# A change to a kernel

A Trainium2 kernel in raw Bass. Each change is traced through the code before it is run; then its result is given, and at the end why.

## The inputs

From the reference program:

~~~python
kernel_name = 'mk_vit_tower_cls_d1_tok_img1024_r4_4e689e'
~~~

The reference program's inputs, by name, type and shape:

~~~text
x: float32 [128, 3, 168, 168]
cls_tok: float32 [1, 1, 256]
L0_tok_pixel_masks: float32 [4, 1, 168, 168]
L0_tok_conv_w: float32 [256, 3, 14, 14]
L0_tok_class_emb: float32 [256]
L0_tok_la_ln_q_g: float32 [256]
L0_tok_la_ln_q_b: float32 [256]
L0_tok_la_wq: float32 [256, 256]
L0_tok_la_ln_kv_g: float32 [256]
L0_tok_la_ln_kv_b: float32 [256]
L0_tok_la_wkv: float32 [256, 512]
L0_tok_la_proj_w: float32 [256, 256]
L0_tok_la_proj_b: float32 [256]
L0_tok_ga_ln_q_g: float32 [256]
L0_tok_ga_ln_q_b: float32 [256]
L0_tok_ga_wq: float32 [256, 256]
L0_tok_ga_ln_kv_g: float32 [256]
L0_tok_ga_ln_kv_b: float32 [256]
L0_tok_ga_wkv: float32 [256, 512]
L0_tok_ga_proj_w: float32 [256, 256]
L0_tok_ga_proj_b: float32 [256]
L0_tok_mod_w: float32 [256, 256]
L0_tok_mod_b: float32 [256]
L0_ffn_w_router: float32 [256, 16]
L0_ffn_w_fc: float32 [16, 256, 128]
L0_ffn_w_gate: float32 [16, 256, 128]
L0_ffn_w_proj: float32 [16, 128, 256]
~~~

## The kernel

This version passes the check below. Parts that the changes do not touch are left out, as marked.

~~~python
from contextlib import ExitStack
import concourse.bass as bass
from concourse import mybir
F32 = mybir.dt.float32
I32 = mybir.dt.int32
F32R = mybir.dt.float32r
ALU = mybir.AluOpType
ACT = mybir.ActivationFunctionType
AX_X = mybir.AxisListType.X
P = 128
EPS = 1e-5
IMGS, CH, IMG, PS, CS = 128, 3, 168, 14, 3
C = 256
HEADS, DH = 8, 32
SIDE = IMG // PS // CS
WIN = SIDE * SIDE
KEYS = CS * CS
PIX = CH * PS * PS
KFULL = PIX // P
KREST = PIX - KFULL * P
KPAD = -(-KREST // 16) * 16
GI = 8
NG = IMGS // GI
GW = GI * WIN
GT = GW * KEYS
BLKS = ((0, 44 * KEYS), (44 * KEYS, 42 * KEYS), (86 * KEYS, 42 * KEYS))
NB = len(BLKS)
NPR = 3 * (KFULL + 1)
CONV_C, CONV_D = 40, 21
TW = P // KEYS
TT = TW * KEYS
NTT = -(-GW // TW)
W0 = [min(TW * t, GW - TW) for t in range(NTT)]
TH = NTT * HEADS
QUADS = [range(i, min(i + 4, NTT)) for i in range(0, NTT, 4)]
SCALE = C ** -0.5
TOK = WIN + 2
TI = 7
R = TI * TOK
NT = -(-IMGS // TI)
LASTR = (IMGS - (NT - 1) * TI) * TOK
E, CAP, H = 16, 2, 128
TS = TI * CAP
SLOTS = NT * TS
ES = E * TS
EH = ES // 2
NEG = 1e30
COLS = ("la_ln_q_g", "la_ln_q_b", "la_ln_kv_g", "la_ln_kv_b", "la_proj_b",
        "ga_ln_q_g", "ga_ln_q_b", "ga_ln_kv_g", "ga_ln_kv_b", "class_emb")
def tower(nc, a, out):
    with ExitStack() as ctx:
        stack = ctx
        def sb(name, shape, dt=F32):
            return stack.enter_context(nc.sbuf_tensor(name, shape, dt))
        def sem(name):
            return ctx.enter_context(nc.semaphore(name))
        scratch = nc.dram_tensor("tower_rows", [IMGS * TOK, C], F32, kind="Internal").ap()
        scratch_img = scratch.rearrange("(b t) c -> b t c", t=TOK)
        ident = sb("ident", [P, P])
        mean_ones = sb("mean_ones", [P, P])
# ... lines 61 to 69 left out
        router = sb("router", [P, 2, E])
        col_vectors = sb("col_vectors", [P, len(COLS), 2])
        cols = {n: col_vectors[:, i, :] for i, n in enumerate(COLS)}
        KEPT_ROWS = ("mod_b", "class_emb", "ga_proj_b")
# ... lines 74 to 116 left out
        with ExitStack() as stack:
# ... lines 118 to 123 left out
            SETUP_ROWS = ("la_ln_kv_g", "ga_ln_kv_g")
# ... lines 125 to 137 left out
        h_rows = sb("h_rows", [P, NT, C])
        n_rows = sb("n_rows", [P, NT, C])
        logit = sb("logit", [P, NT, E])
        hot = sb("hot", [P, 2, NT, E])
        gt1 = sb("gt1", [P, NT, E])
        gt2 = sb("gt2", [P, NT, E])
        gt3 = sb("gt3", [P, NT, E])
        take = sb("take", [P, NT * E, CAP])
        give = sb("give", [P, NT * E, CAP])
        gcol = sb("gcol", [P, NT])
        stat6 = sb("stat6", [P, NT, 6])
        row_mv = sb("row_mv", [P, NT, 2])
        row_var = sb("row_var", [P, NT])
        s_slots = sb("s_slots", [P, 4, R])
        soft2 = sb("soft2", [P, 4, 3])
        nt_t = sb("nt_t", [P, 2, 2, R])
        disp = sb("disp", [P, 2, E, TI, CAP])
        comb = sb("comb", [P, 2, E, TI, CAP])
        comb_t = sb("comb_t", [P, 2, 2, R])
        o_rows = sb("o_rows", [P, 2, 2, C])
        hid = sb("hid", [P, 2, 2, SLOTS])
        y_rows = sb("y_rows", [P, 2, C])
        ps = ctx.enter_context(nc.psum_tensor("ps", [P, 8, 512], F32))
# ... lines 161 to 178 left out
        cls_exp, cls_moved, cls_gathered = sem("cls_exp"), sem("cls_moved"), sem("cls_gathered")
        ffn_in, pad_zero = sem("ffn_in"), sem("pad_zero")
        h_in = [sem(f"h_in_{i}") for i in range(3)]
        lot_known = sem("lot_known")
        rows_normal = sem("rows_normal")
        rows_turned, rows_moved = sem("rows_turned"), sem("rows_moved")
        sums_done, sums_masked, max_found = sem("sums_done"), sem("sums_masked"), sem("max_found")
        exped, inverted, weighted = sem("exped"), sem("inverted"), sem("weighted")
        mixed, added = sem("mixed"), sem("added")
        logits_done, logits_moved = sem("logits_done"), sem("logits_moved")
        p2v = sem("p2v")
        gate_exp, ranked = sem("gate_exp"), sem("ranked")
        disp_made, disp_done, disp_moved = sem("disp_made"), sem("disp_done"), sem("disp_moved")
# ... lines 192 to 197 left out
        def mpn(ap):
            return ap.rearrange("(m p) n -> p m n", p=P)
        LASTW = GW - W0[-2]
        CTX_FILLS = ((0, 0), (0, 1), (0, 2), (1, 0), (1, 1))
        NR = 11
        PF, PM, PT = 5, 5, 4
        AF, AM, AT = 5, 1, 4
        RED_HAT = 1 + 5 + NR + 1
        DF = RED_HAT + 2
        QUAD0 = 4 * 2 + 1
        SCORED = NTT + 2 * len(QUADS) + 5 + NR + 1
        SUBTRACTED = SCORED + 2
        SOFTMAXED = SUBTRACTED + 3
        SPREAD = SOFTMAXED + 2
        DM = SPREAD
        LOCAL, PATCHED = 1, 7
        DT = 8
        W_SPLIT = 4
        SQ_DONE = 4 + 2 * 5 + 2 + 2 + 3
        QHAT_DONE = SQ_DONE + 1 + NR + 3
        GQ_DONE = QHAT_DONE + HEADS
        SETUP_V = GQ_DONE + 2
        CLASS_V = SETUP_V + NR
        MASKS = 8 + 8 + 2 + E
        W_DMAS = 2 + 8 + len(KEPT_ROWS) + len(SETUP_ROWS) + 1
        LOTS = (range(0, 4), range(4, 11), range(11, NT))
        LN2_DONE = 2 * NT + len(LOTS) * (1 + NR) + 2 * NT + 1 + NR
        GATE_MAX = LN2_DONE + 2
        HOT_DONE = GATE_MAX + 4 + 5 + 1 + 5
        def cls_ctx_move(move, k, *args):
            move(ctxv[:, k // 2, :, 64 * (k % 2):64 * (k % 2) + 64].rearrange("p h (g b) -> p g h b", b=GI),
                 ps[:, 1 + k, :].rearrange("p (g h b) -> p g h b", g=NG // 2, h=HEADS), *args).then_inc(cls_moved, 1)
# ... lines 230 to 232 left out
        def _(sp):
            def load(g, j):
                c, n = BLKS[j]
                if not isinstance(g, int) or g >= 1:
                    sp.wait_ge(lo_made, g * NB - NB + j + 1)
                src = a["x"][g] if isinstance(g, int) else a["x"][bass.ds(g, 1)].rearrange("o k t -> (o k) t")
                sp.dma_start(x_raw[:, 0:KFULL, c:c + n],
                             src[0:KFULL * P, c:c + n].rearrange("(k p) t -> p k t", p=P)).then_inc(raw_in[j], 16)
                sp.dma_start(x_raw[0:KPAD, KFULL, c:c + n], src[KFULL * P:KFULL * P + KPAD, c:c + n])\
                    .then_inc(raw_in[j], 16)
            def store(g):
                sp.wait_ge(dve_tail, g * DT + PATCHED)
                sp.dma_start(scratch_img[bass.ds(g * GI, GI), 1:1 + WIN, :], patch[:, :]).then_inc(patch_out, 16)
            for j in range(NB):
                load(0, j)
            sp.dma_start(scratch_img[:, 0:1, :], a["cls_tok"].broadcast_to([IMGS, 1, C])).then_inc(patch_out, 16)
            for g in (1, 2, 3):
                for j in range(NB):
                    load(g, j)
            with sp.Fori(1, NG - 3) as g:
                store(g - 1)
                for j in range(NB):
                    load(g + 3, j)
            for g in range(NG - 3, NG + 1):
                store(g - 1)
                if g == NG - 1:
                    sp.wait_ge(conv_done, NG * 2 * NB)
                    sp.dma_start(w_gate[:, :, :, :], a["w_gate"].rearrange("e (m p) h -> p e m h", p=P))\
                        .then_inc(ffn_in, 16)
                    sp.dma_start(w_fc[:, :, :, :], a["w_fc"].rearrange("e (m p) h -> p e m h", p=P))\
                        .then_inc(ffn_in, 16)
                    sp.dma_start(w_proj[:, :, :], a["w_proj"].rearrange("e h c -> h e c")).then_inc(ffn_in, 16)
            sp.wait_ge(pre_v, CLASS_V + 9)
            sp.wait_ge(patch_out, 16 + 16 * NG)
            sp.dma_start(scratch_img[:, 1 + WIN, :], patch[:, :]).then_inc(cls_out, 16)
            sp.wait_ge(cls_out, 16)
            sp.wait_ge(pad_zero, 1)
            for i, lot in enumerate(LOTS):
                for t in lot:
                    n = R if t < NT - 1 else LASTR
                    sp.dma_start(h_rows[0:n, t, :], scratch[t * R:t * R + n, :]).then_inc(h_in[i], 16)
            for t in range(NT):
                sp.wait_ge(y_made, t + 1)
                n = R if t < NT - 1 else LASTR
                sp.dma_start(out[t * R:t * R + n, :], y_rows[0:n, t % 2, :]).then_inc(out_sem[t % 2], 16)
            sp.wait_ge(out_sem[0], 16 * ((NT + 1) // 2))
            sp.wait_ge(out_sem[1], 16 * (NT // 2))
        @block.gpsimd
        def _(pool):
            pool.memset(ident[:, :], 0.0).then_inc(masks_made, 1)
            pool.memset(mean_ones[:, :], 1.0 / C).then_inc(masks_made, 1)
            for m in (own_window, own_image, own_seq, same_seq):
                pool.memset(m[:, :], 1.0).then_inc(masks_made, 1)
            pool.memset(gq_block[:, :, :], 0.0).then_inc(masks_made, 1)
            n = 7
            pool.wait_ge(masks_made, n)
            pool.affine_select(out=ident[:, :], in_=ident[:, :], compare_op=ALU.not_equal, fill=1.0, base=0,
                               pattern=[[-1, P]], channel_multiplier=1).then_inc(masks_made, 1)
            n += 1
            for m, size, pat in ((own_window, KEYS, [[-KEYS, TW]]), (own_image, WIN, [[-WIN, GI]]),
                                 (own_seq, TOK, [[-TOK, TI]]), (same_seq, TOK, [[-TOK, TI], [0, TOK]])):
                up = [[-s, k] for s, k in pat]
                pool.affine_select(out=m[:, :], in_=m[:, :], compare_op=ALU.is_ge, fill=0.0, base=0,
                                   pattern=pat, channel_multiplier=1).then_inc(masks_made, 1)
                n += 1
                pool.wait_ge(masks_made, n)
                pool.affine_select(out=m[:, :], in_=m[:, :], compare_op=ALU.is_ge, fill=0.0, base=size - 1,
                                   pattern=up, channel_multiplier=-1).then_inc(masks_made, 1)
                n += 1
                pool.wait_ge(masks_made, n)
            pool.affine_select(out=earlier[:, :], in_=same_seq[:, :], compare_op=ALU.is_ge, fill=0.0, base=-1,
                               pattern=[[1, R]], channel_multiplier=-1).then_inc(masks_made, 1)
            pool.tensor_scalar(neg_mask[:, :], same_seq[:, :], -1.0, NEG, ALU.add, ALU.mult).then_inc(masks_made, 1)
            for e in range(E):
                pool.memset(rank_w[:, e:e + 1], float(E - e)).then_inc(masks_made, 1)
            n += 2 + E
            assert n == MASKS
            def split_lo(g, j):
                c, n = BLKS[j]
                pool.wait_ge(hi_made, g * NB + j + 1)
                pool.tensor_tensor(x_lo[:, 0:KFULL, c:c + n], x_raw[:, 0:KFULL, c:c + n],
                                   x_hi[:, 0:KFULL, c:c + n].bitcast(F32), ALU.subtract)
                pool.tensor_tensor(x_lo[0:KREST, KFULL, c:c + n], x_raw[0:KREST, KFULL, c:c + n],
                                   x_hi[0:KREST, KFULL, c:c + n].bitcast(F32), ALU.subtract).then_inc(lo_made, 1)
            for j in range(NB):
                split_lo(0, j)
            with pool.Fori(1, NG) as g:
                for j in range(NB):
                    split_lo(g, j)
            pool.wait_ge(pre_v, CLASS_V + 9)
            pool.memset(h_rows[:, NT - 1, :], 0.0).then_inc(pad_zero, 1)
            for i, lot in enumerate(LOTS):
                pool.wait_ge(lot_known, i + 1)
                for t in lot:
                    pool.tensor_scalar(n_rows[0:R, t, :], h_rows[0:R, t, :], row_mv[0:R, t, 0:1], gcol[0:R, t:t + 1],
                                       ALU.subtract, ALU.mult).then_inc(rows_normal, 1)
        @block.scalar
        def _(act):
            act.dma_start(w_conv[:, 0:KFULL, :], a["conv_w"][0:KFULL * P, :].rearrange("(k p) c -> p k c", p=P))\
# ... lines 332 to 341 left out
            def split_hi(g, j):
                c, n = BLKS[j]
                act.wait_ge(raw_in[j], g * 32 + 32)
                if not isinstance(g, int) or g >= 1:
                    act.wait_ge(conv_done, g * 2 * NB - 2 * NB + 2 * j + 2)
                act.activation(x_hi[:, 0:KFULL, c:c + n], x_raw[:, 0:KFULL, c:c + n], ACT.Copy)
                act.activation(x_hi[0:KREST, KFULL, c:c + n], x_raw[0:KREST, KFULL, c:c + n], ACT.Copy)\
                    .then_inc(hi_made, 1)
            def conv_move(g, slot, n):
                c, w = BLKS[n // 2]
                act.wait_ge(conv_done, g * 2 * NB + n + 1)
                act.activation(pe_t[:, slot, n % 2, c:c + w], ps[:, n % 2, 0:w], ACT.Copy).then_inc(conv_moved, 1)
            def front(g):
                act.wait_ge(pe_front, g * PF + 2)
                for m in range(2):
                    act.activation(red_hat_t[:, m, :], ps[:, 3, P * m:P * m + P], ACT.Identity,
                                   bias=cols["la_ln_q_b"][:, m:m + 1], scale=cols["la_ln_q_g"][:, m:m + 1])\
                        .then_inc(act_front, 1)
                act.wait_ge(pe_front, g * PF + 3)
                act.activation(q_t[:, :, :], ps[:, 2, 0:C], ACT.Copy).then_inc(act_front, 1)
            def front_keys(g):
                for i, j in enumerate((0, 2)):
                    act.wait_ge(pe_front, g * PF + 4 + i)
                    act.activation(qk[:, :, j:HEADS:4, :],
                                   ps[:, j, :].rearrange("p (m h w) -> p m h w", m=2, h=2), ACT.Copy)\
                        .then_inc(act_front, 1)
            def tail_a(g):
                act.wait_ge(pe_tail, g * PT + 2)
                for m in range(2):
                    act.activation(lo_part[:, m, :], ps[:, 7, P * m:P * m + P], ACT.Identity,
                                   bias=cols["la_proj_b"][:, m:m + 1]).then_inc(act_tail, 1)
            def tail_b(g):
                act.wait_ge(pe_tail, g * PT + 3)
                act.activation(lo_all[:, bass.ds(g, 1), :], ps[:, 6, C:2 * C], ACT.Copy).then_inc(group_kept, 1)
# ... lines 376 to 443 left out
            for m in range(2):
                act.activation(agg_t[:, m, :], ps[:, 5, P * m:P * m + P], ACT.Identity,
                               bias=gv_bias[:, m:m + 1]).then_inc(cls_gathered, 1)
            def rows_move(i, t):
                act.wait_ge(rows_turned, i * NT + t + 1)
                act.activation(nt_t[:, t % 2, :, :], ps[:, t % 2, 0:2 * R], ACT.Copy).then_inc(rows_moved, 1)
            rows_move(0, 0)
            rows_move(0, 1)
            for i in range(NT + 1):
                if i + 2 < NT:
                    rows_move(0, i + 2)
                if i < NT:
                    act.wait_ge(max_found, i + 1)
                    act.activation(s_slots[0:R, i % 4, :], s_slots[0:R, i % 4, :], ACT.Exp,
                                   bias=soft2[0:R, i % 4, 0:1], accum_out=soft2[0:R, i % 4, 1:2]).then_inc(exped, 1)
                if i >= 1:
                    t = i - 1
                    act.wait_ge(inverted, t + 1)
                    act.activation(s_slots[0:R, t % 4, :], s_slots[0:R, t % 4, :], ACT.Copy,
                                   scale=soft2[0:R, t % 4, 2:3]).then_inc(weighted, 1)
            for t in range(NT):
                rows_move(1, t)
            act.wait_ge(logits_done, NT)
            act.activation(logit[0:R, :, :], ps[0:R, 2, 0:NT * E], ACT.Copy).then_inc(logits_moved, 1)
            act.wait_ge(p2v, GATE_MAX)
            act.activation(gt1[0:R, :, :], gt1[0:R, :, :], ACT.Exp).then_inc(gate_exp, 1)
            for t in range(NT):
                act.wait_ge(disp_done, t + 1)
                for m in range(2):
                    act.activation(xb[:, m, t, :, :], ps[:, t % 2, ES * m:ES * m + ES], ACT.Copy)\
                        .then_inc(disp_moved, 1)
            def silu(e):
                act.wait_ge(up_done, e + 1)
                if e >= 2:
                    act.wait_ge(hid_done, e - 1)
                act.activation(hid[:, e % 2, 0, :], ps[:, 2 * (e % 2), 0:SLOTS], ACT.Silu).then_inc(silu_done, 1)
# ... lines 480 to 488 left out
            for t in range(NT):
                act.wait_ge(outs_turned, t + 1)
                if t >= 2:
                    act.wait_ge(y_done, t - 1)
                act.activation(o_rows[0:EH, t % 2, :, :], ps[0:EH, t % 2, :], ACT.Copy).then_inc(outs_moved, 1)
        @block.tensor
        def _(pe):
# ... lines 496 to 510 left out
                    for m in range(2):
                        last = pe.matmul(ps[:, 4, 2 * i + hc:2 * i + hc + 1], w[:, m, C + P * hc:C + P * hc + P],
                                         cols[bc][:, m:m + 1], start=(m == 0), stop=(m == 1))
            last.then_inc(pre, 1)
            for m in range(2):
                last = pe.matmul(ps[:, 5, 0:1], mean_ones[:, :], cols["class_emb"][:, m:m + 1],
                                 start=(m == 0), stop=(m == 1))
            last.then_inc(pre, 1)
            pe.wait_ge(pre_v, SQ_DONE)
            for m in range(2):
                last = pe.matmul(ps[:, 5, 1:2], mean_ones[:, :], small[:, 4 + m:5 + m], start=(m == 0), stop=(m == 1))
# ... lines 522 to 553 left out
            def turn_window_sums(g, slot):
                pe.wait_ge(red_made, g * 2 * NB + 2 * NB)
                if not isinstance(g, int) or g >= 1:
                    pe.wait_ge(tok_moved, g * (NTT // 2))
                for m in range(2):
                    last = pe.transpose(ps[:, 2, P * m:P * m + P], red_sum[:, slot, m, :], ident[:, :])
                last.then_inc(pe_front, 1)
            def turn_red_hat(g):
                pe.wait_ge(dve_front, g * DF + RED_HAT)
                for m in range(2):
                    last = pe.transpose(ps[:, 3, P * m:P * m + P], red_hat[:, P * m:P * m + P], ident[:, :])
                last.then_inc(pe_front, 1)
            def queries(g):
                pe.wait_ge(act_front, g * AF + 2)
                for hc in range(2):
                    for m in range(2):
                        last = pe.matmul(ps[:, 2, P * hc:P * hc + P], wq[:, m, P * hc:P * hc + P], red_hat_t[:, m, :],
                                         start=(m == 0), stop=(m == 1))
                last.then_inc(pe_front, 1)
# ... lines 573 to 596 left out
            def project(g):
                pe.wait_ge(act_tail, g * AT + 2)
                for m in range(2):
                    for hc in range(2):
                        last = pe.matmul(ps[:, 7, P * m:P * m + P], proj[:, hc, P * m:P * m + P], agg_t[:, hc, :],
                                         start=(hc == 0), stop=(hc == 1))
                last.then_inc(pe_tail, 1)
            def local_out(g):
                pe.wait_ge(dve_tail, g * DT + LOCAL)
                for m in range(2):
                    last = pe.transpose(ps[:, 6, C + P * m:C + P * m + P], lo_t[:, m, :], ident[:, :])
                last.then_inc(pe_tail, 1)
                for m in range(2):
                    pe.matmul(ps[:, 7, 0:C], lo_t[:, m, :], mod_w[:, m, :], start=(m == 0), stop=(m == 1))
                for m in range(2):
                    last = pe.matmul(ps[:, 7, C:C + HEADS], lo_t[:, m, :], gqk[:, m, :], start=(m == 0), stop=(m == 1))
                last.then_inc(pe_tail, 1)
            def body(g, slot, tail=True, nxt=True):
                at = 0
                def conv(n):
                    nonlocal at
                    if nxt:
                        conv_part(g + 1, at, n)
                        at += n
# ... lines 621 to 656 left out
                def weigh(dst, m, t, windows):
                    return pe.matmul(dst, tok[0:TT, t, P * m:P * m + P],
                                     spread[0:TT, HEADS * t:HEADS * t + HEADS, 0:windows], start=True, stop=True)
# ... lines 660 to 703 left out
            pe.wait_ge(pre_v, CLASS_V + 6)
            pe.transpose(ps[:, 0, P:2 * P], s_mat[:, 0:P], ident[:, :]).then_inc(pre, 1)
            pe.wait_ge(pre_v, CLASS_V + 8)
            pe.wait_ge(group_kept, NG)
# ... lines 708 to 725 left out
            for hc in range(2):
                last = pe.matmul(ps[:, 6, 0:C], agg_t[:, hc, :], gproj[:, hc, :], start=(hc == 0), stop=(hc == 1))
            last.then_inc(pre, 1)
            def turn_rows(i, t):
                pe.wait_ge(rows_normal, i * NT + t + 1)
                if i or t >= 2:
                    pe.wait_ge(rows_moved, i * NT + t - 1)
                for m in range(2):
                    last = pe.transpose(ps[:, t % 2, R * m:R * m + R], n_rows[0:R, t, P * m:P * m + P],
                                        ident[0:R, 0:R])
                last.then_inc(rows_turned, 1)
            def products(t):
                pe.wait_ge(rows_moved, t + 1)
                if t >= 2:
                    pe.wait_ge(sums_masked, t - 1)
                for m in range(2):
                    last = pe.matmul(ps[0:R, 2 + t % 2, 0:R], nt_t[:, t % 2, m, :], nt_t[:, t % 2, m, :],
                                     start=(m == 0), stop=(m == 1))
                last.then_inc(sums_done, 1)
            turn_rows(0, 0)
            turn_rows(0, 1)
            products(0)
            for i in range(NT + 1):
                if i + 2 < NT:
                    turn_rows(0, i + 2)
                if i + 1 < NT:
                    products(i + 1)
                if i >= 1:
                    t = i - 1
                    pe.wait_ge(weighted, t + 1)
                    if t >= 2:
                        pe.wait_ge(added, t - 1)
                    pe.matmul(ps[0:R, 4 + t % 2, 0:C], s_slots[0:R, t % 4, :], n_rows[0:R, t, :],
                              start=True, stop=True).then_inc(mixed, 1)
            turn_rows(1, 0)
            for t in range(NT):
                if t + 1 < NT:
                    turn_rows(1, t + 1)
                pe.wait_ge(rows_moved, NT + t + 1)
                for m in range(2):
                    last = pe.matmul(ps[0:R, 2, E * t:E * t + E], nt_t[:, t % 2, m, :], router[:, m, :],
                                     start=(m == 0), stop=(m == 1))
                last.then_inc(logits_done, 1)
            pe.wait_ge(p2v, HOT_DONE)
            pe.matmul(ps[0:R, 4, 0:NT * E], earlier[0:R, :], hot[0:R, 0, :, :], start=True, stop=True)
            pe.matmul(ps[0:R, 5, 0:NT * E], same_seq[0:R, :], hot[0:R, 0, :, :], start=True, stop=False)
            pe.matmul(ps[0:R, 5, 0:NT * E], earlier[0:R, :], hot[0:R, 1, :, :], start=False, stop=True)\
                .then_inc(ranked, 1)
            for t in range(NT):
                pe.wait_ge(disp_made, t + 1)
                if t >= 2:
                    pe.wait_ge(disp_moved, 2 * t - 2)
                for m in range(2):
# ... lines 779 to 832 left out
        def _(dve):
            def rsqrt(step, settled, v, y, n):
                p = v.shape[0]
                a, b = newton[0:p, 0, 0:n], newton[0:p, 1, 0:n]
                step(dve.tensor_scalar(a.bitcast(I32), v.bitcast(I32), 1, None, ALU.logical_shift_right))
                settled()
                step(dve.tensor_scalar(y.bitcast(I32), a.bitcast(I32), -1.0, float(0x5f3759df), ALU.mult, ALU.add))
                for _ in range(3):
                    settled()
                    step(dve.tensor_tensor(a, y, y, ALU.mult))
                    settled()
                    step(dve.scalar_tensor_tensor(out=b, in0=a, scalar=-0.5, in1=v, op0=ALU.mult, op1=ALU.mult))
                    settled()
                    step(dve.scalar_tensor_tensor(out=y, in0=b, scalar=1.5, in1=y, op0=ALU.add, op1=ALU.mult))
            made = 0
            def first(ins):
                nonlocal made
                made += 1
                ins.then_inc(pre_v, 1)
            def first_settled():
                dve.wait_ge(pre_v, made)
# ... lines 854 to 858 left out
            for kk, k0, k1 in ((P, 0, KFULL), (KREST, KFULL, KFULL + 1)):
                dve.tensor_tensor(w_lo[0:kk, k0:k1, :], w_conv[0:kk, k0:k1, :], w_hi[0:kk, k0:k1, :].bitcast(F32),
                                  ALU.subtract).then_inc(w_split, 1)
            for w, f, gn in ((wkv, wv_fold, "la_ln_kv_g"), (gwkv, gwv_fold, "ga_ln_kv_g")):
                for m in range(2):
# ... lines 864 to 880 left out
            dve.wait_ge(pre, 5)
            first(dve.tensor_copy(v_bias[:, :], ps[:, 4, 0:2]))
            first(dve.tensor_copy(gv_bias[:, :], ps[:, 4, 2:4]))
            dve.wait_ge(pre, 6)
            dve.wait_ge(pre_v, made)
            first(dve.tensor_copy(small[:, 0:1], ps[:, 5, 0:1]))
            dve.wait_ge(pre_v, made)
# ... lines 888 to 913 left out
            def variance(step, settled, st, eps, dst, v):
                step(dve.tensor_scalar(v[:, 1:2], st[:, 1:2], st[:, 4:5], None, ALU.subtract))
                step(dve.tensor_scalar(v[:, 2:3], st[:, 2:3], st[:, 5:6], 4.0 / C, ALU.add, ALU.mult))
                settled()
                step(dve.scalar_tensor_tensor(out=v[:, 3:4], in0=v[:, 1:2], scalar=v[:, 1:2], in1=v[:, 2:3],
                                              op0=ALU.mult, op1=ALU.add))
                settled()
                step(dve.tensor_scalar(dst, v[:, 3:4], 0.25, eps, ALU.mult, ALU.add))
            def window_sums(g, slot, n):
                c, w = BLKS[n // 2]
                dve.wait_ge(conv_moved, g * 2 * NB + n + 1)
                dve.tensor_reduce(red_sum[:, slot, n % 2, c // KEYS:(c + w) // KEYS],
                                  pe_t[:, slot, n % 2, c:c + w].rearrange("p (w k) -> p w k", k=KEYS), AX_X, ALU.add)\
                    .then_inc(red_made, 1)
            def front(g, between=None):
                n = 0
                def step(ins):
                    nonlocal n
                    n += 1
                    ins.then_inc(dve_front, 1)
                def settled():
                    dve.wait_ge(dve_front, g * DF + n)
# ... lines 936 to 953 left out
            def tail_step(ins):
                nonlocal tail_n
                tail_n += 1
                ins.then_inc(dve_tail, 1)
            def tail_local(g, slot):
                nonlocal tail_n
                tail_n = 0
                dve.wait_ge(act_tail, g * AT + 4)
                tail_step(dve.scalar_tensor_tensor(out=lo_t[:, :, :], in0=red_sum[:, slot, :, :], scalar=1.0 / KEYS,
                                                   in1=lo_part[:, :, :], op0=ALU.mult, op1=ALU.add))
# ... lines 964 to 977 left out
                def step(ins):
                    nonlocal n
                    n += 1
                    ins.then_inc(dve_main, 1)
                def settled():
                    dve.wait_ge(dve_main, g * DM + n)
                def sums(i):
                    if nxt:
                        window_sums(g + 1, 1 - slot, i)
                made_at = {}
                def mask(q):
                    dve.wait_ge(pe_main, g * PM + 1 + q)
                    a = HEADS * len(QUADS[q])
                    step(dve.tensor_tensor(masked[0:TT, q % 2, 0:a, :],
                                           ps[0:TT, 4 + q % 2, 0:a * TW].rearrange("p (a w) -> p a w", w=TW),
                                           own_window[0:TT, :].unsqueeze(1).broadcast_to([TT, a, TW]), ALU.mult))
                    made_at[q] = n
                def reduce(q):
                    dve.wait_ge(dve_main, g * DM + made_at[q])
                    a = HEADS * len(QUADS[q])
                    step(dve.tensor_reduce(score[0:TT, 4 * q:4 * q + len(QUADS[q]), :], masked[0:TT, q % 2, 0:a, :],
                                           AX_X, ALU.add))
# ... lines 1000 to 1110 left out
            def step(ins):
                nonlocal n2
                n2 += 1
                ins.then_inc(p2v, 1)
            def settled():
                dve.wait_ge(p2v, n2)
            def row_stats(t):
                step(dve.bn_stats(stat6[0:R, t, :], h_rows[0:R, t, :]))
                dve.wait_ge(p2v, n2)
                step(dve.bn_aggr(row_mv[0:R, t, :], stat6[0:R, t, :]))
            def row_rstd(tiles):
                lo, hi = tiles[0], tiles[-1] + 1
                settled()
                step(dve.tensor_scalar(row_var[0:R, lo:hi], row_mv[0:R, lo:hi, 1], EPS, None, ALU.add))
                settled()
                rsqrt(step, settled, row_var[0:R, lo:hi], gcol[0:R, lo:hi], hi - lo)
            def lot_stats(i):
                dve.wait_ge(h_in[i], 16 * len(LOTS[i]))
                for t in LOTS[i]:
                    step(dve.bn_stats(stat6[0:R, t, :], h_rows[0:R, t, :]))
                settled()
                for t in LOTS[i]:
                    step(dve.bn_aggr(row_mv[0:R, t, :], stat6[0:R, t, :]))
                row_rstd(LOTS[i])
                settled()
                dve.sem_inc(lot_known, 1)
            dve.wait_ge(pad_zero, 1)
            lot_stats(0)
            lot_stats(1)
            for i in range(NT + 2):
                if i == 4:
                    lot_stats(2)
                if i < NT:
                    dve.wait_ge(sums_done, i + 1)
                    if i >= 4:
                        dve.wait_ge(mixed, i - 3)
                    dve.tensor_tensor(s_slots[0:R, i % 4, :], ps[0:R, 2 + i % 2, 0:R], neg_mask[0:R, :], ALU.add)\
                        .then_inc(sums_masked, 1)
                if 1 <= i <= NT:
                    t = i - 1
                    dve.wait_ge(exped, t + 1)
                    dve.reciprocal(soft2[0:R, t % 4, 2:3], soft2[0:R, t % 4, 1:2]).then_inc(inverted, 1)
                if i < NT:
                    dve.wait_ge(sums_masked, i + 1)
                    dve.tensor_reduce(soft2[0:R, i % 4, 0:1], s_slots[0:R, i % 4, :], AX_X, ALU.max, negate=True)\
                        .then_inc(max_found, 1)
                if i >= 2:
                    t = i - 2
                    dve.wait_ge(mixed, t + 1)
                    dve.tensor_tensor(h_rows[0:R, t, :], h_rows[0:R, t, :], ps[0:R, 4 + t % 2, 0:C], ALU.add)\
                        .then_inc(added, 1)
                    dve.wait_ge(added, t + 1)
                    row_stats(t)
            row_rstd(range(NT))
            settled()
            for t in range(NT):
                dve.tensor_scalar(n_rows[0:R, t, :], h_rows[0:R, t, :], row_mv[0:R, t, 0:1], gcol[0:R, t:t + 1],
                                  ALU.subtract, ALU.mult).then_inc(rows_normal, 1)
            assert n2 == LN2_DONE, n2
            dve.wait_ge(logits_moved, 1)
            lg = logit[0:R, :, :]
            def wide(col):
                return col.unsqueeze(2).broadcast_to([R, NT, E])
            step(dve.tensor_reduce(gcol[0:R, :], lg, AX_X, ALU.max))
            settled()
            step(dve.tensor_tensor(gt1[0:R, :, :], lg, wide(gcol[0:R, :]), ALU.subtract))
            assert n2 == GATE_MAX
            dve.wait_ge(gate_exp, 1)
            step(dve.tensor_reduce(gcol[0:R, :], gt1[0:R, :, :], AX_X, ALU.add))
            settled()
            step(dve.reciprocal(gcol[0:R, :], gcol[0:R, :]))
            settled()
            step(dve.tensor_tensor(lg, gt1[0:R, :, :], wide(gcol[0:R, :]), ALU.mult))
            settled()
            step(dve.tensor_copy(gt1[0:R, :, :], lg))
            settled()
            rw = rank_w[0:R, :].unsqueeze(1).broadcast_to([R, NT, E])
            for k in range(2):
                step(dve.tensor_reduce(gcol[0:R, :], gt1[0:R, :, :], AX_X, ALU.max))
                settled()
                step(dve.tensor_tensor(gt2[0:R, :, :], gt1[0:R, :, :], wide(gcol[0:R, :]), ALU.is_equal))
                settled()
                step(dve.tensor_tensor(gt2[0:R, :, :], gt2[0:R, :, :], rw, ALU.mult))
                settled()
                step(dve.tensor_reduce(gcol[0:R, :], gt2[0:R, :, :], AX_X, ALU.max))
                settled()
                step(dve.tensor_tensor(hot[0:R, k, :, :], gt2[0:R, :, :], wide(gcol[0:R, :]), ALU.is_equal))
                settled()
                if k == 0:
                    step(dve.scalar_tensor_tensor(out=gt1[0:R, :, :], in0=hot[0:R, 0, :, :], scalar=-2.0,
                                                  in1=gt1[0:R, :, :], op0=ALU.mult, op1=ALU.add))
                    settled()
            assert n2 == HOT_DONE, (n2, HOT_DONE)
            dve.wait_ge(ranked, 1)
# ... lines 1205 to 1217 left out
            def per_slot(dst, src, t, made_sem):
                dve.tensor_tensor(dst[0:R, t % 2, :, :, :],
                                  src[0:R, E * t:E * t + E, :].unsqueeze(2).broadcast_to([R, E, TI, CAP]),
                                  by_seq, ALU.mult).then_inc(made_sem, 1)
# ... lines 1222 to 1239 left out
            def comb_move(t):
                b = t % 2
                dve.wait_ge(outs_turned, t + 1)
                if t >= 2:
                    dve.wait_ge(y_done, t - 1)
                dve.tensor_copy(comb_t[0:EH, b, :, :],
                                ps[0:EH, 2 + b, 0:C].rearrange("p (k r) -> p k r", k=2)[:, :, 0:R])\
                    .then_inc(comb_moved, 1)
# ... lines 1248 to 1262 left out
def kernel(**inputs):
# ... lines 1264 to 1282 left out
    aps = {n: nc.dram_tensor("in_" + n, x.shape, F32, kind="ExternalInput").ap() for n, x in arrays.items()}
    out = nc.dram_tensor("out_rows", (IMGS * TOK, C), F32, kind="ExternalOutput").ap()
# ... lines 1285 to 1288 left out
~~~

## The check

Each version is built for the chip and then run in the instruction-level simulator with its race detector on. The run must end, and the outputs must be finite and agree with the reference within bounds. A version can fail by a data race, a semaphore race, a deadlock, NaN or inf, wrong values, a read of memory that it has not written, or a refusal by the build. The simulator fills memory that was never written with NaN and refuses most reads of bytes that still belong to an earlier tile.

## Change 1, to the kernel above

~~~diff
--- before.py
+++ after.py
@@ -144,13 +144,16 @@
         gt3 = sb("gt3", [P, NT, E])
         take = sb("take", [P, NT * E, CAP])
         give = sb("give", [P, NT * E, CAP])
-        gcol = sb("gcol", [P, NT])
+        gate_col = sb("gate_col", [P, NT])
         stat6 = sb("stat6", [P, NT, 6])
         row_mv = sb("row_mv", [P, NT, 2])
         row_var = sb("row_var", [P, NT])
+        row_rstd = sb("row_rstd", [P, NT])
+        row_shift = sb("row_shift", [P, NT])
         s_slots = sb("s_slots", [P, 4, R])
         soft2 = sb("soft2", [P, 4, 3])
         nt_t = sb("nt_t", [P, 2, 2, R])
+        h_t = sb("h_t", [P, 2, 2, R])
         disp = sb("disp", [P, 2, E, TI, CAP])
         comb = sb("comb", [P, 2, E, TI, CAP])
         comb_t = sb("comb_t", [P, 2, 2, R])
@@ -179,13 +182,13 @@
         cls_exp, cls_moved, cls_gathered = sem("cls_exp"), sem("cls_moved"), sem("cls_gathered")
         ffn_in, pad_zero = sem("ffn_in"), sem("pad_zero")
         h_in = [sem(f"h_in_{i}") for i in range(3)]
-        lot_known = sem("lot_known")
-        rows_normal = sem("rows_normal")
+        rows_normal = [sem("even_rows_normal"), sem("odd_rows_normal")]
+        h_turned, h_turned_moved = sem("h_turned"), sem("h_turned_moved")
         rows_turned, rows_moved = sem("rows_turned"), sem("rows_moved")
         sums_done, sums_masked, max_found = sem("sums_done"), sem("sums_masked"), sem("max_found")
         exped, inverted, weighted = sem("exped"), sem("inverted"), sem("weighted")
         mixed, added = sem("mixed"), sem("added")
-        logits_done, logits_moved = sem("logits_done"), sem("logits_moved")
+        logits_done = sem("logits_done")
         p2v = sem("p2v")
         gate_exp, ranked = sem("gate_exp"), sem("ranked")
         disp_made, disp_done, disp_moved = sem("disp_made"), sem("disp_done"), sem("disp_moved")
@@ -213,7 +216,7 @@
         LOCAL, PATCHED = 1, 7
         DT = 8
         W_SPLIT = 4
-        SQ_DONE = 4 + 2 * 5 + 2 + 2 + 3
+        SQ_DONE = 4 + 2 * 5 + 2 + 3 + 3
         QHAT_DONE = SQ_DONE + 1 + NR + 3
         GQ_DONE = QHAT_DONE + HEADS
         SETUP_V = GQ_DONE + 2
@@ -221,9 +224,16 @@
         MASKS = 8 + 8 + 2 + E
         W_DMAS = 2 + 8 + len(KEPT_ROWS) + len(SETUP_ROWS) + 1
         LOTS = (range(0, 4), range(4, 11), range(11, NT))
-        LN2_DONE = 2 * NT + len(LOTS) * (1 + NR) + 2 * NT + 1 + NR
-        GATE_MAX = LN2_DONE + 2
-        HOT_DONE = GATE_MAX + 4 + 5 + 1 + 5
+        LATE = 4
+        LOT_KNOWN = [sum(2 * len(lot) + 2 + NR for lot in LOTS[:i + 1]) for i in range(len(LOTS))]
+        LOT_KNOWN[-1] += 2 * (LATE - 3)
+        LN2_DONE = 2 * NT + len(LOTS) * (2 + NR) + 2 * NT + 2 + NR
+        GATE_MAX = LN2_DONE + 3
+        HOT_DONE = GATE_MAX + 3 + 5 + 1 + 5
+        def lot_of(t):
+            return next(i for i, lot in enumerate(LOTS) if t in lot)
+        def normals(ln, t):
+            return ln * len(range(t % 2, NT, 2)) + t // 2 + 1
         def cls_ctx_move(move, k, *args):
             move(ctxv[:, k // 2, :, 64 * (k % 2):64 * (k % 2) + 64].rearrange("p h (g b) -> p g h b", b=GI),
                  ps[:, 1 + k, :].rearrange("p (g h b) -> p g h b", g=NG // 2, h=HEADS), *args).then_inc(cls_moved, 1)
@@ -321,11 +331,14 @@
                     split_lo(g, j)
             pool.wait_ge(pre_v, CLASS_V + 9)
             pool.memset(h_rows[:, NT - 1, :], 0.0).then_inc(pad_zero, 1)
-            for i, lot in enumerate(LOTS):
-                pool.wait_ge(lot_known, i + 1)
-                for t in lot:
-                    pool.tensor_scalar(n_rows[0:R, t, :], h_rows[0:R, t, :], row_mv[0:R, t, 0:1], gcol[0:R, t:t + 1],
-                                       ALU.subtract, ALU.mult).then_inc(rows_normal, 1)
+            for t in range(0, NT, 2):
+                pool.wait_ge(p2v, LOT_KNOWN[lot_of(t)])
+                pool.tensor_scalar(n_rows[0:R, t, :], h_rows[0:R, t, :], row_mv[0:R, t, 0:1], row_rstd[0:R, t:t + 1],
+                                   ALU.subtract, ALU.mult).then_inc(rows_normal[0], 1)
+            pool.wait_ge(p2v, LN2_DONE)
+            for t in range(0, NT, 2):
+                pool.tensor_scalar(n_rows[0:R, t, :], h_rows[0:R, t, :], row_mv[0:R, t, 0:1], row_rstd[0:R, t:t + 1],
+                                   ALU.subtract, ALU.mult).then_inc(rows_normal[0], 1)
         @block.scalar
         def _(act):
             act.dma_start(w_conv[:, 0:KFULL, :], a["conv_w"][0:KFULL * P, :].rearrange("(k p) c -> p k c", p=P))\
@@ -444,29 +457,40 @@
             for m in range(2):
                 act.activation(agg_t[:, m, :], ps[:, 5, P * m:P * m + P], ACT.Identity,
                                bias=gv_bias[:, m:m + 1]).then_inc(cls_gathered, 1)
-            def rows_move(i, t):
-                act.wait_ge(rows_turned, i * NT + t + 1)
+            def rows_move(t):
+                act.wait_ge(rows_turned, t + 1)
                 act.activation(nt_t[:, t % 2, :, :], ps[:, t % 2, 0:2 * R], ACT.Copy).then_inc(rows_moved, 1)
-            rows_move(0, 0)
-            rows_move(0, 1)
-            for i in range(NT + 1):
-                if i + 2 < NT:
-                    rows_move(0, i + 2)
+            def normal(t):
+                act.activation(n_rows[0:R, t, :], h_rows[0:R, t, :], ACT.Identity, bias=row_shift[0:R, t:t + 1],
+                               scale=row_rstd[0:R, t:t + 1]).then_inc(rows_normal[1], 1)
+            for t in (1, 3):
+                act.wait_ge(p2v, LOT_KNOWN[lot_of(t)])
+                normal(t)
+            for t in range(3):
+                rows_move(t)
+            for i in range(NT + 5):
+                if i % 2 == 0 and i + 5 < NT:
+                    act.wait_ge(p2v, LOT_KNOWN[lot_of(i + 5)])
+                    normal(i + 5)
+                if i + 3 < NT:
+                    rows_move(i + 3)
+                if 5 <= i:
+                    t = i - 5
+                    act.wait_ge(h_turned, t + 1)
+                    act.activation(h_t[:, t % 2, :, :], ps[:, 6, 0:2 * R], ACT.Copy).then_inc(h_turned_moved, 1)
+                if 1 <= i <= NT:
+                    t = i - 1
+                    act.wait_ge(inverted, t + 1)
+                    act.activation(s_slots[0:R, t % 4, :], s_slots[0:R, t % 4, :], ACT.Copy,
+                                   scale=soft2[0:R, t % 4, 2:3]).then_inc(weighted, 1)
                 if i < NT:
                     act.wait_ge(max_found, i + 1)
                     act.activation(s_slots[0:R, i % 4, :], s_slots[0:R, i % 4, :], ACT.Exp,
                                    bias=soft2[0:R, i % 4, 0:1], accum_out=soft2[0:R, i % 4, 1:2]).then_inc(exped, 1)
-                if i >= 1:
-                    t = i - 1
-                    act.wait_ge(inverted, t + 1)
-                    act.activation(s_slots[0:R, t % 4, :], s_slots[0:R, t % 4, :], ACT.Copy,
-                                   scale=soft2[0:R, t % 4, 2:3]).then_inc(weighted, 1)
-            for t in range(NT):
-                rows_move(1, t)
-            act.wait_ge(logits_done, NT)
-            act.activation(logit[0:R, :, :], ps[0:R, 2, 0:NT * E], ACT.Copy).then_inc(logits_moved, 1)
             act.wait_ge(p2v, GATE_MAX)
             act.activation(gt1[0:R, :, :], gt1[0:R, :, :], ACT.Exp).then_inc(gate_exp, 1)
+            for t in range(1, NT, 2):
+                normal(t)
             for t in range(NT):
                 act.wait_ge(disp_done, t + 1)
                 for m in range(2):
@@ -511,6 +535,8 @@
                     for m in range(2):
                         last = pe.matmul(ps[:, 4, 2 * i + hc:2 * i + hc + 1], w[:, m, C + P * hc:C + P * hc + P],
                                          cols[bc][:, m:m + 1], start=(m == 0), stop=(m == 1))
+            for m in range(2):
+                last = pe.matmul(ps[:, 4, E:2 * E], mean_ones[:, :], router[:, m, :], start=(m == 0), stop=(m == 1))
             last.then_inc(pre, 1)
             for m in range(2):
                 last = pe.matmul(ps[:, 5, 0:1], mean_ones[:, :], cols["class_emb"][:, m:m + 1],
@@ -726,10 +752,10 @@
             for hc in range(2):
                 last = pe.matmul(ps[:, 6, 0:C], agg_t[:, hc, :], gproj[:, hc, :], start=(hc == 0), stop=(hc == 1))
             last.then_inc(pre, 1)
-            def turn_rows(i, t):
-                pe.wait_ge(rows_normal, i * NT + t + 1)
-                if i or t >= 2:
-                    pe.wait_ge(rows_moved, i * NT + t - 1)
+            def turn_rows(t):
+                pe.wait_ge(rows_normal[t % 2], normals(0, t))
+                if t >= 2:
+                    pe.wait_ge(rows_moved, t - 1)
                 for m in range(2):
                     last = pe.transpose(ps[:, t % 2, R * m:R * m + R], n_rows[0:R, t, P * m:P * m + P],
                                         ident[0:R, 0:R])
@@ -742,36 +768,44 @@
                     last = pe.matmul(ps[0:R, 2 + t % 2, 0:R], nt_t[:, t % 2, m, :], nt_t[:, t % 2, m, :],
                                      start=(m == 0), stop=(m == 1))
                 last.then_inc(sums_done, 1)
-            turn_rows(0, 0)
-            turn_rows(0, 1)
-            products(0)
-            for i in range(NT + 1):
-                if i + 2 < NT:
-                    turn_rows(0, i + 2)
-                if i + 1 < NT:
-                    products(i + 1)
-                if i >= 1:
-                    t = i - 1
-                    pe.wait_ge(weighted, t + 1)
-                    if t >= 2:
-                        pe.wait_ge(added, t - 1)
-                    pe.matmul(ps[0:R, 4 + t % 2, 0:C], s_slots[0:R, t % 4, :], n_rows[0:R, t, :],
-                              start=True, stop=True).then_inc(mixed, 1)
-            turn_rows(1, 0)
-            for t in range(NT):
-                if t + 1 < NT:
-                    turn_rows(1, t + 1)
-                pe.wait_ge(rows_moved, NT + t + 1)
-                for m in range(2):
-                    last = pe.matmul(ps[0:R, 2, E * t:E * t + E], nt_t[:, t % 2, m, :], router[:, m, :],
+            def mix(t):
+                pe.wait_ge(weighted, t + 1)
+                if t >= 2:
+                    pe.wait_ge(added, t - 1)
+                pe.matmul(ps[0:R, 4 + t % 2, 0:C], s_slots[0:R, t % 4, :], n_rows[0:R, t, :],
+                          start=True, stop=True).then_inc(mixed, 1)
+            def turn_h(t):
+                pe.wait_ge(added, t + 1)
+                if t >= 1:
+                    pe.wait_ge(h_turned_moved, t)
+                for m in range(2):
+                    last = pe.transpose(ps[:, 6, R * m:R * m + R], h_rows[0:R, t, P * m:P * m + P], ident[0:R, 0:R])
+                last.then_inc(h_turned, 1)
+            def route(t):
+                pe.wait_ge(h_turned_moved, t + 1)
+                for m in range(2):
+                    last = pe.matmul(ps[0:R, 7, E * t:E * t + E], h_t[:, t % 2, m, :], router[:, m, :],
                                      start=(m == 0), stop=(m == 1))
                 last.then_inc(logits_done, 1)
+            for t in range(3):
+                turn_rows(t)
+            for t in range(2):
+                products(t)
+            for i in range(NT + 6):
+                if i + 3 < NT:
+                    turn_rows(i + 3)
+                if i + 2 < NT:
+                    products(i + 2)
+                for stage, ago in ((mix, 2), (turn_h, 4), (route, 6)):
+                    if 0 <= i - ago < NT:
+                        stage(i - ago)
             pe.wait_ge(p2v, HOT_DONE)
             pe.matmul(ps[0:R, 4, 0:NT * E], earlier[0:R, :], hot[0:R, 0, :, :], start=True, stop=True)
             pe.matmul(ps[0:R, 5, 0:NT * E], same_seq[0:R, :], hot[0:R, 0, :, :], start=True, stop=False)
             pe.matmul(ps[0:R, 5, 0:NT * E], earlier[0:R, :], hot[0:R, 1, :, :], start=False, stop=True)\
                 .then_inc(ranked, 1)
             for t in range(NT):
+                pe.wait_ge(rows_normal[t % 2], normals(1, t))
                 pe.wait_ge(disp_made, t + 1)
                 if t >= 2:
                     pe.wait_ge(disp_moved, 2 * t - 2)
@@ -881,6 +915,8 @@
             dve.wait_ge(pre, 5)
             first(dve.tensor_copy(v_bias[:, :], ps[:, 4, 0:2]))
             first(dve.tensor_copy(gv_bias[:, :], ps[:, 4, 2:4]))
+            first(dve.tensor_tensor(router[:, :, :], router[:, :, :],
+                                    ps[:, 4, E:2 * E].unsqueeze(1).broadcast_to([P, 2, E]), ALU.subtract))
             dve.wait_ge(pre, 6)
             dve.wait_ge(pre_v, made)
             first(dve.tensor_copy(small[:, 0:1], ps[:, 5, 0:1]))
@@ -1118,12 +1154,15 @@
                 step(dve.bn_stats(stat6[0:R, t, :], h_rows[0:R, t, :]))
                 dve.wait_ge(p2v, n2)
                 step(dve.bn_aggr(row_mv[0:R, t, :], stat6[0:R, t, :]))
-            def row_rstd(tiles):
+            def find_rstd(tiles):
                 lo, hi = tiles[0], tiles[-1] + 1
                 settled()
                 step(dve.tensor_scalar(row_var[0:R, lo:hi], row_mv[0:R, lo:hi, 1], EPS, None, ALU.add))
                 settled()
-                rsqrt(step, settled, row_var[0:R, lo:hi], gcol[0:R, lo:hi], hi - lo)
+                rsqrt(step, settled, row_var[0:R, lo:hi], row_rstd[0:R, lo:hi], hi - lo)
+                settled()
+                step(dve.scalar_tensor_tensor(out=row_shift[0:R, lo:hi], in0=row_mv[0:R, lo:hi, 0], scalar=-1.0,
+                                              in1=row_rstd[0:R, lo:hi], op0=ALU.mult, op1=ALU.mult))
             def lot_stats(i):
                 dve.wait_ge(h_in[i], 16 * len(LOTS[i]))
                 for t in LOTS[i]:
@@ -1131,14 +1170,13 @@
                 settled()
                 for t in LOTS[i]:
                     step(dve.bn_aggr(row_mv[0:R, t, :], stat6[0:R, t, :]))
-                row_rstd(LOTS[i])
-                settled()
-                dve.sem_inc(lot_known, 1)
+                find_rstd(LOTS[i])
+                assert n2 == LOT_KNOWN[i]
             dve.wait_ge(pad_zero, 1)
             lot_stats(0)
             lot_stats(1)
-            for i in range(NT + 2):
-                if i == 4:
+            for i in range(NT + 3):
+                if i == LATE:
                     lot_stats(2)
                 if i < NT:
                     dve.wait_ge(sums_done, i + 1)
@@ -1154,51 +1192,50 @@
                     dve.wait_ge(sums_masked, i + 1)
                     dve.tensor_reduce(soft2[0:R, i % 4, 0:1], s_slots[0:R, i % 4, :], AX_X, ALU.max, negate=True)\
                         .then_inc(max_found, 1)
-                if i >= 2:
-                    t = i - 2
+                if i >= 3:
+                    t = i - 3
                     dve.wait_ge(mixed, t + 1)
                     dve.tensor_tensor(h_rows[0:R, t, :], h_rows[0:R, t, :], ps[0:R, 4 + t % 2, 0:C], ALU.add)\
                         .then_inc(added, 1)
                     dve.wait_ge(added, t + 1)
                     row_stats(t)
-            row_rstd(range(NT))
-            settled()
-            for t in range(NT):
-                dve.tensor_scalar(n_rows[0:R, t, :], h_rows[0:R, t, :], row_mv[0:R, t, 0:1], gcol[0:R, t:t + 1],
-                                  ALU.subtract, ALU.mult).then_inc(rows_normal, 1)
+            find_rstd(range(NT))
             assert n2 == LN2_DONE, n2
-            dve.wait_ge(logits_moved, 1)
             lg = logit[0:R, :, :]
             def wide(col):
                 return col.unsqueeze(2).broadcast_to([R, NT, E])
-            step(dve.tensor_reduce(gcol[0:R, :], lg, AX_X, ALU.max))
+            dve.wait_ge(logits_done, NT)
             settled()
-            step(dve.tensor_tensor(gt1[0:R, :, :], lg, wide(gcol[0:R, :]), ALU.subtract))
+            step(dve.tensor_tensor(lg, ps[0:R, 7, 0:NT * E].rearrange("p (t e) -> p t e", t=NT),
+                                   wide(row_rstd[0:R, :]), ALU.mult))
+            settled()
+            step(dve.tensor_reduce(gate_col[0:R, :], lg, AX_X, ALU.max))
+            settled()
+            step(dve.tensor_tensor(gt1[0:R, :, :], lg, wide(gate_col[0:R, :]), ALU.subtract))
             assert n2 == GATE_MAX
             dve.wait_ge(gate_exp, 1)
-            step(dve.tensor_reduce(gcol[0:R, :], gt1[0:R, :, :], AX_X, ALU.add))
+            step(dve.tensor_reduce(gate_col[0:R, :], gt1[0:R, :, :], AX_X, ALU.add))
             settled()
-            step(dve.reciprocal(gcol[0:R, :], gcol[0:R, :]))
+            step(dve.reciprocal(gate_col[0:R, :], gate_col[0:R, :]))
             settled()
-            step(dve.tensor_tensor(lg, gt1[0:R, :, :], wide(gcol[0:R, :]), ALU.mult))
-            settled()
-            step(dve.tensor_copy(gt1[0:R, :, :], lg))
+            step(dve.tensor_tensor(lg, gt1[0:R, :, :], wide(gate_col[0:R, :]), ALU.mult))
             settled()
             rw = rank_w[0:R, :].unsqueeze(1).broadcast_to([R, NT, E])
             for k in range(2):
-                step(dve.tensor_reduce(gcol[0:R, :], gt1[0:R, :, :], AX_X, ALU.max))
-                settled()
-                step(dve.tensor_tensor(gt2[0:R, :, :], gt1[0:R, :, :], wide(gcol[0:R, :]), ALU.is_equal))
+                left = lg if k == 0 else gt1[0:R, :, :]
+                step(dve.tensor_reduce(gate_col[0:R, :], left, AX_X, ALU.max))
+                settled()
+                step(dve.tensor_tensor(gt2[0:R, :, :], left, wide(gate_col[0:R, :]), ALU.is_equal))
                 settled()
                 step(dve.tensor_tensor(gt2[0:R, :, :], gt2[0:R, :, :], rw, ALU.mult))
                 settled()
-                step(dve.tensor_reduce(gcol[0:R, :], gt2[0:R, :, :], AX_X, ALU.max))
-                settled()
-                step(dve.tensor_tensor(hot[0:R, k, :, :], gt2[0:R, :, :], wide(gcol[0:R, :]), ALU.is_equal))
+                step(dve.tensor_reduce(gate_col[0:R, :], gt2[0:R, :, :], AX_X, ALU.max))
+                settled()
+                step(dve.tensor_tensor(hot[0:R, k, :, :], gt2[0:R, :, :], wide(gate_col[0:R, :]), ALU.is_equal))
                 settled()
                 if k == 0:
                     step(dve.scalar_tensor_tensor(out=gt1[0:R, :, :], in0=hot[0:R, 0, :, :], scalar=-2.0,
-                                                  in1=gt1[0:R, :, :], op0=ALU.mult, op1=ALU.add))
+                                                  in1=lg, op0=ALU.mult, op1=ALU.add))
                     settled()
             assert n2 == HOT_DONE, (n2, HOT_DONE)
             dve.wait_ge(ranked, 1)
~~~

### Trace

**Step 1. Hunks in order.**
- Buffers: `gcol` becomes `gate_col`; `row_rstd`, `row_shift` and `h_t` (`[P, 2, 2, R]`) are new. `nt_t` keeps two slots.
- Semaphores: `lot_known` and `logits_moved` go. `rows_normal` becomes an even/odd pair. `h_turned` and `h_turned_moved` are new.
- Constants: `SQ_DONE` grows by one; `LATE`, `LOT_KNOWN`, `LN2_DONE`, `GATE_MAX` and `HOT_DONE` are recounted.
- Pool: normalises even tiles in both norms, waiting on `p2v`.
- Scalar: normalises odd tiles; the loop is re-staggered, with `h_t` copies from bank 6.
- Tensor: router mean into bank 4 columns 16..31; re-staggered loop with `mix`, `turn_h` (bank 6) and `route` (bank 7).
- Vector: centres `router`, makes `row_shift`, adds one trip later, forms the logits from bank 7.

**Step 2. Numbers and counts.** WIN = 16, TOK = 18, R = 126, NT = 19, NT*E = 304. `rsqrt` makes 1+1+9 = 11 steps, so `find_rstd` makes 13. `LOT_KNOWN` = 21, 48, 77+2 = 79. On the vector engine `lot_stats(2)` runs at i = 4, after one `row_stats` (i = 3, t = 0): 48+2+29 = 79, which agrees. `LN2_DONE` = 38+39+38+13 = 128 matches the steps. `GATE_MAX` = 131 counts multiply, reduce and subtract. The next stretch has three steps before the ranking loop, so `HOT_DONE` agrees too. The asserts hold.

**Step 3. Is the router centring right and legal?** n·r = rstd·(h·r − mean(h)·Σr), and mean(h)·Σr equals h·mean(r), so subtracting the column mean of `router` and scaling by `row_rstd` gives the same logits. `mean_ones` holds 1/C and both halves accumulate. The extra group shares bank 4 with finished groups; its `start` clears bits, not data, as the Trainium skill's PSUM page states. `pre` still gets one increment there, and `dve.wait_ge(pre, 5)` precedes the in-place subtraction, which has one PSUM input. Later tensor reads of `router` follow `pe.wait_ge(pre_v, SQ_DONE)`. The load wait for `router` is among the left-out lines, so nothing rests on it.

**Step 4. Do the normalisations have their inputs?** `normals(0, t)` = t//2+1; ten even tiles come from Pool, nine odd from scalar: 1, 3, then i = 0, 2, ..., 12 give 5..17. Each follows `p2v` at its lot's last step, `row_shift`, so `row_mv`, `row_rstd` and `h_rows` are ready. The second-norm rewrite of `row_rstd` and `row_mv` comes after `mixed`, which depends on the first reads.

**Step 5. Deadlock?** Trip i of the tensor engine needs scalar trip i−1, the mask of vector trip i, and for `turn_h(i-4)` the copy `h_t` of tile i−5 in scalar trip i. That copy needs only `rows_move(i+3)` (tensor trip i, issued earlier) and `turn_h(i-5)` (trip i−1). Vector trip i needs tensor trip i−1 and scalar trip i−1. At scalar i = 6, `LOT_KNOWN` 79 comes from vector trip 4, already passed for `exp(5)`. Ends: tensor trip 24 routes 18, scalar trip 23 copies 18, vector trip 21 adds 18. There is no cycle.

**Step 6. PSUM banks.** Banks 0/1 are guarded by `rows_moved`, 2/3 by `sums_masked`, 4/5 by `added`, 6 by `h_turned_moved`; 7 is read only after `logits_done` reaches 19. These close.

**Step 7. Is an `nt_t` slot overwritten while still read?** The writer is `act.activation(nt_t[:, t % 2, :, :], ...)`, waiting only on `act.wait_ge(rows_turned, t + 1)`. The reader is `products(t)`. No semaphore tells scalar that `products(t-2)` finished; the protection is that `turn_rows(t)` is queued after `products(t-2)` on the tensor engine, whose matmuls complete in program order per the Trainium skill's tensor engine page.

Middle trip: `turn_rows(9)` at i = 6, `products(7)` at i = 5. Protected. t = 3: `turn_rows(3)` at i = 0, after `products(1)` in the prologue. Protected.

t = 2: the new prologue is `for t in range(3): turn_rows(t)` and only then `for t in range(2): products(t)`. So `turn_rows(2)` is queued before `products(0)`. Scalar runs `for t in range(3): rows_move(t)`, and `rows_move(2)` starts when `rows_turned` is 3, which says nothing of `products(0)`. It writes `nt_t[:, 0]`, which `products(0)` reads as both operands.

Could another wait order them? Scalar's waits before that point are `p2v` 21 and `rows_turned` 1, 2, 3. `products(0)` waits for `rows_moved` 1, already met when `turn_rows(2)` started. Neither side waits for the other, so read and write overlap freely. The old prologue queued `products(0)` before `turn_rows(0, 2)`, and that order is gone.

**Step 8. The same question for `h_t`.** `turn_h(t)` and `route(t-2)` both fall in tensor trip t+4, and the stage tuple puts `turn_h` first. The copy of tile t into `h_t[:, t % 2]` waits for `h_turned` t+1, so it can start before `route(t-2)` has read that slot. For t ≤ 10, scalar trip t+5 first waits in `rows_move(t+8)` for a transpose in tensor trip t+5, which follows `route(t-2)`. From t = 11 `i + 3 < NT` is false (16+3 = 19), so that cover ends. The preceding `exp(15)` depends on `products(15)` in tensor trip 13 and on earlier mixes, not on `route(9)` in trip 15. A second unordered pair exists for tile 11.

**Step 9. Remaining places.** `s_slots` reuse waits for `mixed` i−3, hence tile i−4 is consumed. In the ranking, `left` is `lg` for k = 0 and `gt1 = -2*hot + lg` afterwards, consistent with the dropped copy. Second-norm writes to `n_rows` follow `LN2_DONE` or `GATE_MAX`, hence all of `mixed`; the dispatch waits on `normals(1, t)`.

**Step 10. Weighing.** Counts, algebra and progress hold. Two write-after-read pairs are unordered: `rows_move(2)` against `products(0)` on `nt_t` slot 0, and late `h_t` copies against `route`. The first is met first and is unordered on every schedule, so the race detector is expected to report it before any value is compared.

Verdict before the run: it fails with a data race (chance of passing: 4 in 100).

### Result

The version failed with a data race.

~~~text
RaceCondition: Single-core race (core 0)
WRITE(nt_t) without proper synchronization with prior op READ(nt_t) which is PE instruction #3325, but this WRITE is only synchronized with PE instructions through #3324.
Prior Instruction I-2471 :  PE Matmult wait:S[rows_moved]>=1 out=[dt.float32@ps_set+1024:[[4096, 126], [1, 126]]] in=[dt.float32@nt_t_set:[[504, 128], [1, 126]], dt.float32@nt_t_set:[[504, 128], [1, 126]]] start_tensor_calc=True stop_tensor_calc=False tile_size=(128, 128) tile_position=(0, 0) 
Current Instruction I-894 : ACT Activation wait:S[rows_turned]>=3 out=[dt.float32@nt_t_set:[[504, 128], [1, 252]]] in=[dt.float32@ps_set:[[4096, 128], [1, 252]], 0, 1, 0] func=ActivationFunctionType.Copy  update:S[rows_moved]++1
~~~

## Trying a fix

Step 7 found it: I-894 is the copy of `rows_move(2)` after `rows_turned` 3, I-2471 a matmul of `products(0)`, queued behind `turn_rows(2)`. The repair queues `products(0)` first. Step 8's `h_t` pair has the same slip, so `route` goes ahead of `turn_h`.

~~~diff
--- before.py
+++ after.py
@@ -788,8 +788,9 @@
                                      start=(m == 0), stop=(m == 1))
                 last.then_inc(logits_done, 1)
-            for t in range(3):
-                turn_rows(t)
-            for t in range(2):
-                products(t)
+            turn_rows(0)
+            turn_rows(1)
+            products(0)
+            turn_rows(2)
+            products(1)
             for i in range(NT + 6):
                 if i + 3 < NT:
@@ -797,5 +798,5 @@
                 if i + 2 < NT:
                     products(i + 2)
-                for stage, ago in ((mix, 2), (turn_h, 4), (route, 6)):
+                for stage, ago in ((mix, 2), (route, 6), (turn_h, 4)):
                     if 0 <= i - ago < NT:
                         stage(i - ago)
~~~

`rows_turned` 3 now follows `products(0)`, and `h_turned` t+1 follows `route(t-2)`, so each copy's existing wait covers the slot's readers. No count changes. `route(i-6)` needs the copy made in scalar trip i-1, earlier than the one `turn_h(i-4)` already waits for, so no cycle arises. The remaining risk is a fault in left-out lines, such as later uses of banks 6 and 7 or the load wait of `router`. Chance of passing: 88 in 100.

The patched version passed the check.

The pass confirms that the two reorderings together leave no race, deadlock or wrong value in the simulator; the patched version was not run on a chip. It cures the fault. No run tested the `h_t` hunk alone. Given up are `turn_rows(2)` ahead of `products(0)` and `turn_h` ahead of `route` in a trip. A wait on `sums_done` for t-1 in `rows_move(t)`, from t = 2, would be another place for the first pair.

## Why change 1 failed

The rule, from the code and the Trainium skill's architecture page, is that engines run independently and only semaphores order them. Before the change `products(0)` stood ahead of `turn_rows(0, 2)`, so the wait for the third turn also covered that read. A chip therefore has the hazard too; whether timing would spare the data was not run.

The trace in hindsight. Step 7 decided it: it named the writer, the reader, the slot and the prologue order.

The second pair in step 8, `h_t` for tile 11 against `route(9)`, recounts correctly: `turn_h(11)` and `route(9)` share trip 15, and `rows_move(i + 3)` stops after i = 15. No run shows it, since the first race ended the failing version and the patched version reorders both pairs.

The pass bears out, in the simulator, the counts of step 2 and the router algebra of step 3; for progress it speaks for the patched order, whose waits are those of step 5 with `route` and `turn_h` exchanged. Step 3 left the load of `router` open because its wait is among the left-out lines; the pass gives no sign of a fault there.

To carry over. When a software pipeline is deepened by issuing a producer stage one tile earlier, recheck each rotating buffer whose reuse rests only on queue order: the last read of a slot must still be queued before the instruction whose semaphore releases the next write to it, in the prologue and in the drain trips too.
